# Field-pair kernel: later duo transposes, gathers spread over the quads, and the index load moved to the GpSimd queue

A Trainium2 kernel in raw Bass, reviewed for correctness before it was run.

## The reference

~~~python
import numpy as np
import jax
import jax.numpy as jnp
def _softmax(x, axis=-1):
    return jax.nn.softmax(x, axis=axis)
def _gelu(x):
    return jax.nn.gelu(x, approximate=True)
def _silu(x):
    return jax.nn.silu(x)
def _sigmoid(x):
    return jax.nn.sigmoid(x)
def _layernorm(x, axis=-1, eps=1e-05):
    m = jnp.mean(x, axis=axis, keepdims=True)
    v = jnp.var(x, axis=axis, keepdims=True)
    return (x - m) / jnp.sqrt(v + eps)
def _scatter_add(tgt, idx, src, axis=0):
    return tgt.at[idx].add(src)
def _segment_sum(src, seg, n):
    return jax.ops.segment_sum(src, seg, n)
kernel_name = 'mk_dlrm_tower_d1_rec_r8_851d7a'
def setup_inputs(seed: int=0):
    np.random.seed(seed)
    _w = jnp.asarray
    def _rec_inputs():
        import jax
        import jax.numpy as jnp
        _tk = jax.random.key(seed)
        dense_ctx = jax.random.normal(jax.random.fold_in(_tk, 190), (2048, 16), jnp.float32)
        ids = jnp.stack([jax.random.randint(jax.random.fold_in(_tk, 200 + f), (2048,), 0, v, jnp.int32) for f, v in enumerate([1000, 12500, 1250, 1250, 125000, 12500, 12500, 1000, 125000, 12500, 1000, 1000, 1000, 125000, 1000, 1250, 1250, 12500, 1000, 1250, 1000, 1000, 1250, 12500, 1250, 12500, 12500, 1000, 1250, 1000, 1000, 1000, 1000, 1000, 1000, 1000, 1000, 1000, 1000, 1000])], axis=1)
        tbl_0 = 0.05 * jax.random.normal(jax.random.fold_in(_tk, 500 + 0), (1000, 64), jnp.float32)
        tbl_1 = 0.05 * jax.random.normal(jax.random.fold_in(_tk, 500 + 1), (12500, 64), jnp.float32)
        tbl_2 = 0.05 * jax.random.normal(jax.random.fold_in(_tk, 500 + 2), (1250, 64), jnp.float32)
        tbl_3 = 0.05 * jax.random.normal(jax.random.fold_in(_tk, 500 + 3), (1250, 64), jnp.float32)
        tbl_4 = 0.05 * jax.random.normal(jax.random.fold_in(_tk, 500 + 4), (125000, 64), jnp.float32)
        tbl_5 = 0.05 * jax.random.normal(jax.random.fold_in(_tk, 500 + 5), (12500, 64), jnp.float32)
        tbl_6 = 0.05 * jax.random.normal(jax.random.fold_in(_tk, 500 + 6), (12500, 64), jnp.float32)
        tbl_7 = 0.05 * jax.random.normal(jax.random.fold_in(_tk, 500 + 7), (1000, 64), jnp.float32)
        tbl_8 = 0.05 * jax.random.normal(jax.random.fold_in(_tk, 500 + 8), (125000, 64), jnp.float32)
        tbl_9 = 0.05 * jax.random.normal(jax.random.fold_in(_tk, 500 + 9), (12500, 64), jnp.float32)
        tbl_10 = 0.05 * jax.random.normal(jax.random.fold_in(_tk, 500 + 10), (1000, 64), jnp.float32)
        tbl_11 = 0.05 * jax.random.normal(jax.random.fold_in(_tk, 500 + 11), (1000, 64), jnp.float32)
        tbl_12 = 0.05 * jax.random.normal(jax.random.fold_in(_tk, 500 + 12), (1000, 64), jnp.float32)
        tbl_13 = 0.05 * jax.random.normal(jax.random.fold_in(_tk, 500 + 13), (125000, 64), jnp.float32)
        tbl_14 = 0.05 * jax.random.normal(jax.random.fold_in(_tk, 500 + 14), (1000, 64), jnp.float32)
        tbl_15 = 0.05 * jax.random.normal(jax.random.fold_in(_tk, 500 + 15), (1250, 64), jnp.float32)
        tbl_16 = 0.05 * jax.random.normal(jax.random.fold_in(_tk, 500 + 16), (1250, 64), jnp.float32)
        tbl_17 = 0.05 * jax.random.normal(jax.random.fold_in(_tk, 500 + 17), (12500, 64), jnp.float32)
        tbl_18 = 0.05 * jax.random.normal(jax.random.fold_in(_tk, 500 + 18), (1000, 64), jnp.float32)
        tbl_19 = 0.05 * jax.random.normal(jax.random.fold_in(_tk, 500 + 19), (1250, 64), jnp.float32)
        tbl_20 = 0.05 * jax.random.normal(jax.random.fold_in(_tk, 500 + 20), (1000, 64), jnp.float32)
        tbl_21 = 0.05 * jax.random.normal(jax.random.fold_in(_tk, 500 + 21), (1000, 64), jnp.float32)
        tbl_22 = 0.05 * jax.random.normal(jax.random.fold_in(_tk, 500 + 22), (1250, 64), jnp.float32)
        tbl_23 = 0.05 * jax.random.normal(jax.random.fold_in(_tk, 500 + 23), (12500, 64), jnp.float32)
        tbl_24 = 0.05 * jax.random.normal(jax.random.fold_in(_tk, 500 + 24), (1250, 64), jnp.float32)
        tbl_25 = 0.05 * jax.random.normal(jax.random.fold_in(_tk, 500 + 25), (12500, 64), jnp.float32)
        tbl_26 = 0.05 * jax.random.normal(jax.random.fold_in(_tk, 500 + 26), (12500, 64), jnp.float32)
        tbl_27 = 0.05 * jax.random.normal(jax.random.fold_in(_tk, 500 + 27), (1000, 64), jnp.float32)
        tbl_28 = 0.05 * jax.random.normal(jax.random.fold_in(_tk, 500 + 28), (1250, 64), jnp.float32)
        tbl_29 = 0.05 * jax.random.normal(jax.random.fold_in(_tk, 500 + 29), (1000, 64), jnp.float32)
        tbl_30 = 0.05 * jax.random.normal(jax.random.fold_in(_tk, 500 + 30), (1000, 64), jnp.float32)
        tbl_31 = 0.05 * jax.random.normal(jax.random.fold_in(_tk, 500 + 31), (1000, 64), jnp.float32)
        tbl_32 = 0.05 * jax.random.normal(jax.random.fold_in(_tk, 500 + 32), (1000, 64), jnp.float32)
        tbl_33 = 0.05 * jax.random.normal(jax.random.fold_in(_tk, 500 + 33), (1000, 64), jnp.float32)
        tbl_34 = 0.05 * jax.random.normal(jax.random.fold_in(_tk, 500 + 34), (1000, 64), jnp.float32)
        tbl_35 = 0.05 * jax.random.normal(jax.random.fold_in(_tk, 500 + 35), (1000, 64), jnp.float32)
        tbl_36 = 0.05 * jax.random.normal(jax.random.fold_in(_tk, 500 + 36), (1000, 64), jnp.float32)
        tbl_37 = 0.05 * jax.random.normal(jax.random.fold_in(_tk, 500 + 37), (1000, 64), jnp.float32)
        tbl_38 = 0.05 * jax.random.normal(jax.random.fold_in(_tk, 500 + 38), (1000, 64), jnp.float32)
        tbl_39 = 0.05 * jax.random.normal(jax.random.fold_in(_tk, 500 + 39), (1000, 64), jnp.float32)
        _rk = jax.random.fold_in(_tk, 7)
        W_top1 = 0.0354441 * jax.random.normal(jax.random.fold_in(_tk, 801), (796, 512), jnp.float32)
        W_top2 = 0.0441942 * jax.random.normal(jax.random.fold_in(_tk, 802), (512, 256), jnp.float32)
        W_top3 = 0.0625 * jax.random.normal(jax.random.fold_in(_tk, 803), (256, 1), jnp.float32)
        b_top1 = jnp.zeros((512,), jnp.float32)
        b_top2 = jnp.zeros((256,), jnp.float32)
        return (dense_ctx, ids, tbl_0, tbl_1, tbl_2, tbl_3, tbl_4, tbl_5, tbl_6, tbl_7, tbl_8, tbl_9, tbl_10, tbl_11, tbl_12, tbl_13, tbl_14, tbl_15, tbl_16, tbl_17, tbl_18, tbl_19, tbl_20, tbl_21, tbl_22, tbl_23, tbl_24, tbl_25, tbl_26, tbl_27, tbl_28, tbl_29, tbl_30, tbl_31, tbl_32, tbl_33, tbl_34, tbl_35, tbl_36, tbl_37, tbl_38, tbl_39, W_top1, b_top1, W_top2, b_top2, W_top3)
    dense_ctx, ids, tbl_0, tbl_1, tbl_2, tbl_3, tbl_4, tbl_5, tbl_6, tbl_7, tbl_8, tbl_9, tbl_10, tbl_11, tbl_12, tbl_13, tbl_14, tbl_15, tbl_16, tbl_17, tbl_18, tbl_19, tbl_20, tbl_21, tbl_22, tbl_23, tbl_24, tbl_25, tbl_26, tbl_27, tbl_28, tbl_29, tbl_30, tbl_31, tbl_32, tbl_33, tbl_34, tbl_35, tbl_36, tbl_37, tbl_38, tbl_39, W_top1, b_top1, W_top2, b_top2, W_top3 = _rec_inputs()
    def _L0_rec_setup():
        import jax, jax.numpy as jnp
        import numpy as np
        B, N, E = (1024, 40, 64)
        P = N * (N - 1) // 2
        def _pair_indices(n):
            row, col = ([], [])
            for i in range(n - 1):
                for j in range(i + 1, n):
                    row.append(i)
                    col.append(j)
            return (np.asarray(row), np.asarray(col))
        key = jax.random.key(seed)
        k1, k2 = jax.random.split(key)
        inputs = jax.random.normal(k1, (B, N, E), dtype=jnp.float32)
        std = float(np.sqrt(2.0 / (E + E)))
        param = jax.random.normal(k2, (E, P, E), dtype=jnp.float32) * std
        return {'inputs': inputs, 'param': param}
    _L0_rec_all = _L0_rec_setup()
    _L0_rec_in = {k: v for k, v in _L0_rec_all.items() if k in ('param',)}
    del _L0_rec_all
    return {'dense_ctx': dense_ctx, 'ids': ids, 'tbl_0': tbl_0, 'tbl_1': tbl_1, 'tbl_2': tbl_2, 'tbl_3': tbl_3, 'tbl_4': tbl_4, 'tbl_5': tbl_5, 'tbl_6': tbl_6, 'tbl_7': tbl_7, 'tbl_8': tbl_8, 'tbl_9': tbl_9, 'tbl_10': tbl_10, 'tbl_11': tbl_11, 'tbl_12': tbl_12, 'tbl_13': tbl_13, 'tbl_14': tbl_14, 'tbl_15': tbl_15, 'tbl_16': tbl_16, 'tbl_17': tbl_17, 'tbl_18': tbl_18, 'tbl_19': tbl_19, 'tbl_20': tbl_20, 'tbl_21': tbl_21, 'tbl_22': tbl_22, 'tbl_23': tbl_23, 'tbl_24': tbl_24, 'tbl_25': tbl_25, 'tbl_26': tbl_26, 'tbl_27': tbl_27, 'tbl_28': tbl_28, 'tbl_29': tbl_29, 'tbl_30': tbl_30, 'tbl_31': tbl_31, 'tbl_32': tbl_32, 'tbl_33': tbl_33, 'tbl_34': tbl_34, 'tbl_35': tbl_35, 'tbl_36': tbl_36, 'tbl_37': tbl_37, 'tbl_38': tbl_38, 'tbl_39': tbl_39, 'W_top1': W_top1, 'b_top1': b_top1, 'W_top2': W_top2, 'b_top2': b_top2, 'W_top3': W_top3, 'L0_rec_param': _L0_rec_in['param']}
def reference(dense_ctx, ids, tbl_0, tbl_1, tbl_2, tbl_3, tbl_4, tbl_5, tbl_6, tbl_7, tbl_8, tbl_9, tbl_10, tbl_11, tbl_12, tbl_13, tbl_14, tbl_15, tbl_16, tbl_17, tbl_18, tbl_19, tbl_20, tbl_21, tbl_22, tbl_23, tbl_24, tbl_25, tbl_26, tbl_27, tbl_28, tbl_29, tbl_30, tbl_31, tbl_32, tbl_33, tbl_34, tbl_35, tbl_36, tbl_37, tbl_38, tbl_39, W_top1, b_top1, W_top2, b_top2, W_top3, L0_rec_param):
    import jax
    import jax.numpy as jnp
    def _L0_rec_ref(inputs, param):
        import jax, jax.numpy as jnp
        import numpy as np
        B, N, E = (1024, 40, 64)
        P = N * (N - 1) // 2
        def _pair_indices(n):
            row, col = ([], [])
            for i in range(n - 1):
                for j in range(i + 1, n):
                    row.append(i)
                    col.append(j)
            return (np.asarray(row), np.asarray(col))
        n = inputs.shape[1]
        rowidx, colidx = _pair_indices(n)
        p = inputs[:, rowidx]
        q = inputs[:, colidx]
        out = jnp.einsum('bie,fie,bif->bi', p, param, q)
        return out[:, None, :]
    e = jnp.stack([tbl_0[ids[:, 0]], tbl_1[ids[:, 1]], tbl_2[ids[:, 2]], tbl_3[ids[:, 3]], tbl_4[ids[:, 4]], tbl_5[ids[:, 5]], tbl_6[ids[:, 6]], tbl_7[ids[:, 7]], tbl_8[ids[:, 8]], tbl_9[ids[:, 9]], tbl_10[ids[:, 10]], tbl_11[ids[:, 11]], tbl_12[ids[:, 12]], tbl_13[ids[:, 13]], tbl_14[ids[:, 14]], tbl_15[ids[:, 15]], tbl_16[ids[:, 16]], tbl_17[ids[:, 17]], tbl_18[ids[:, 18]], tbl_19[ids[:, 19]], tbl_20[ids[:, 20]], tbl_21[ids[:, 21]], tbl_22[ids[:, 22]], tbl_23[ids[:, 23]], tbl_24[ids[:, 24]], tbl_25[ids[:, 25]], tbl_26[ids[:, 26]], tbl_27[ids[:, 27]], tbl_28[ids[:, 28]], tbl_29[ids[:, 29]], tbl_30[ids[:, 30]], tbl_31[ids[:, 31]], tbl_32[ids[:, 32]], tbl_33[ids[:, 33]], tbl_34[ids[:, 34]], tbl_35[ids[:, 35]], tbl_36[ids[:, 36]], tbl_37[ids[:, 37]], tbl_38[ids[:, 38]], tbl_39[ids[:, 39]]], axis=1)
    z = _L0_rec_ref(e, L0_rec_param)
    z = z.reshape(z.shape[0], -1)
    h = jnp.concatenate([z, dense_ctx], axis=1)
    h = jnp.maximum(h @ W_top1 + b_top1, 0.0)
    h = jnp.maximum(h @ W_top2 + b_top2, 0.0)
    y = h @ W_top3
    return y
_drawn_inputs = setup_inputs
def setup_inputs(seed=0):
    import zlib
    import numpy as np
    out = dict(_drawn_inputs(seed))
    spreads = {'b_top1': (0.0, 0.1), 'b_top2': (0.0, 0.1)}
    factors = {}
    for name, (base, spread) in spreads.items():
        noise = np.random.default_rng([zlib.crc32(name.encode()), seed]).standard_normal(out[name].shape)
        drawn = base * np.exp(spread * noise) if base else spread * noise
        out[name] = jnp.asarray(drawn.astype(out[name].dtype))
    for name, factor in factors.items():
        out[name] = (out[name] * factor).astype(out[name].dtype)
    return out
~~~

## The kernel before

This version passed the check below.

~~~python
from contextlib import ExitStack
import concourse.bass as bass
import numpy as np
from concourse import mybir
F32 = mybir.dt.float32
F32R = mybir.dt.float32r
I32 = mybir.dt.int32
ALU = mybir.AluOpType
ACT = mybir.ActivationFunctionType
P = 128
FIELDS = 40
E = 64
B = 2048
CHUNK = 1024
CHUNKS = B // CHUNK
SUB = 512
SUBS = CHUNK // SUB
BT = CHUNK // P
DENSE = 16
H1, H2 = 512, 256
DUOS = FIELDS // 2
TILES = [(c, k) for c in range(1, FIELDS) for k in range((c + 1) // 2)]
NT = len(TILES)
FIRST = {k * k: k for k in range(DUOS)}
QUAD = 4
NQ = NT // QUAD
SLOTS = P // QUAD // 2
NG = -(-NQ // SLOTS)
DENSE_ROW = 2 * (NQ - (NG - 1) * SLOTS)
assert NT == DUOS * DUOS and NQ * QUAD == NT and DENSE_ROW + DENSE <= 32
Y = 3
PROD = 2 * QUAD
STAGE = 4
AHEAD = 2
RAW = 2
SPLIT = 2
ITEMS = [("duo", 0)]
for _t in range(NT):
    ITEMS.append(("tile", _t))
    if _t in FIRST and FIRST[_t] + 1 < DUOS:
        ITEMS.append(("duo", FIRST[_t] + 1))
NI = len(ITEMS)
STEPS = [("h1", s, m) for s in range(SUBS) for m in range(H1 // P)]
STEPS += [("h2", s, m) for s in range(SUBS) for m in range(H2 // P)]
STEPS += [("y", s, 0) for s in range(SUBS)]
MLP = len(STEPS)
def pair_index(r, c):
    return r * (2 * FIELDS - 1 - r) // 2 + c - r - 1
def fm_mlp_kernel(nc, dense_t, ids_t, tables, param_q, W1g, b1t, W2t, b2t, W3t, out):
    out_v = out.rearrange("(a n) o -> a (n o)", n=SUB)
    with ExitStack() as ctx:
        def sb(name, shape, dt=F32):
            return ctx.enter_context(nc.sbuf_tensor(name, shape, dt))
        def sem(name):
            return ctx.enter_context(nc.semaphore(name))
        ident = sb("ident", [P, P])
        sel = sb("sel", [P, SLOTS * 32])
        idx = sb("idx", [P, FIELDS, BT], I32)
        stage = sb("stage", [P, STAGE, BT, 2 * E])
        emb_t = sb("emb_t", [P, DUOS, CHUNK])
        cols = sb("cols", [P, 2, 2, CHUNK], F32R)
        raw = sb("raw", [P, RAW, QUAD * P])
        w_hi = sb("w_hi", [P, SPLIT, QUAD * P], F32R)
        w_lo = sb("w_lo", [P, SPLIT, QUAD * P], F32R)
        prod = sb("prod", [P, PROD, CHUNK])
        z = sb("z", [P, NG, CHUNK])
        W1 = sb("W1", [P, NG, H1])
        W2 = sb("W2", [P, H1 // P, H2])
        W3 = sb("W3", [P, H2 // P])
        b1 = sb("b1", [P, H1 // P])
        b2 = sb("b2", [P, H2 // P])
        h1 = prod[:, 0:4, :].rearrange("p (s a) (b n) -> p s (a b) n", s=SUBS, n=SUB)
        h2 = prod[:, 4:6, :].rearrange("p s (b n) -> p s b n", n=SUB)
        y_out = z[0:1, 0, :].rearrange("p (s n) -> p s n", n=SUB)
        ring = ctx.enter_context(nc.psum_tensor("ring", [P, Y, CHUNK], F32))
        z_ps = ctx.enter_context(nc.psum_tensor("z_ps", [P, CHUNK], F32))
        consts_loaded = sem("consts_loaded")
        consts_made = sem("consts_made")
        ident_zero = sem("ident_zero")
        sel_zero = sem("sel_zero")
        idx_loaded = sem("idx_loaded")
        gathered = [sem(f"gathered{i}") for i in range(STAGE)]
        slot_taken = sem("slot_taken")
        cols_hi = sem("cols_hi")
        raw_loaded = [sem(f"raw_loaded{i}") for i in range(RAW)]
        hi_ready = sem("hi_ready")
        lo_ready = sem("lo_ready")
        item_ready = sem("item_ready")
        item_done = sem("item_done")
        quad_summed = sem("quad_summed")
        z_saved = sem("z_saved")
        dense_loaded = sem("dense_loaded")
        mlp_ready = sem("mlp_ready")
        mlp_used = sem("mlp_used")
        stored = sem("stored")
        output_left = sem("output_left")
        block = ctx.enter_context(nc.Block())
        item_at = {x: i for i, x in enumerate(ITEMS)}
        def items_to(c, kind, n):
            return c * NI + (item_at[kind, n] + 1 if n >= 0 else 0) + 1
        def quads_to(c, q):
            return c * NQ + max(q + 1, 0) + 1
        def mlp_to(c, step):
            return c * MLP + STEPS.index(step) + 2
        @block.sync
        def _(sp):
            sp.dma_start(b1[:], b1t).then_inc(consts_loaded, 16)
            sp.dma_start(b2[:], b2t).then_inc(consts_loaded, 16)
            sp.dma_start(W3[:], W3t).then_inc(consts_loaded, 16)
            sp.dma_start(W1[:], W1g).then_inc(consts_loaded, 16)
            sp.dma_start(W2[:], W2t).then_inc(consts_loaded, 16)
            sp.sem_inc(output_left, 1)
            with sp.Fori(0, CHUNKS) as c:
                sp.wait_ge(item_ready, items_to(c, "duo", -1))
                sp.dma_start(idx[:], ids_t[bass.ds(c, 1)].rearrange("a p f t -> (a p) f t")).then_inc(idx_loaded, 16)
                for q in range(NQ):
                    sp.wait_ge(hi_ready, quads_to(c, q - RAW))
                    sp.wait_ge(lo_ready, quads_to(c, q - RAW))
                    for h in range(2):
                        sp.dma_start(raw[E * h : E * h + E, q % RAW, :], param_q[q]).then_inc(raw_loaded[q % RAW], 16)
                sp.wait_ge(z_saved, (c + 1) * NG + 1)
                sp.dma_start(
                    z[DENSE_ROW : DENSE_ROW + DENSE, NG - 1, :], dense_t[:, bass.ds(c * CHUNK, CHUNK)]
                ).then_inc(dense_loaded, 16)
                for s in range(SUBS):
                    sp.wait_ge(mlp_used, mlp_to(c, ("y", s, 0)))
                    sp.dma_start(out_v[bass.ds(c * SUBS + s, 1), :], y_out[:, s, :]).then_inc(stored, 16)
                sp.wait_ge(stored, 16 * SUBS * (c + 1))
                sp.sem_inc(output_left, 1)
        @block.gpsimd
        def _(pool):
            pool.memset(ident[:], 0.0).then_inc(ident_zero, 1)
            pool.wait_ge(ident_zero, 1)
            pool.affine_select(
                out=ident[:], in_=ident[:], compare_op=ALU.not_equal, fill=1.0, base=0, pattern=[[-1, P]],
                channel_multiplier=1,
            ).then_inc(consts_made, 1)
            def gather(c, k):
                if k == 0:
                    pool.wait_ge(idx_loaded, (c + 1) * 16)
                pool.wait_ge(item_ready, items_to(c, "duo", k - STAGE))
                pool.sem_inc(slot_taken, 1)
                for t in range(BT):
                    for h in range(2):
                        f = 2 * k + h
                        pool.indirect_dma_start(
                            stage[:, k % STAGE, t, E * h : E * h + E], None, tables[f],
                            bass.IndirectOffsetOnAxis(ap=idx[:, f, t : t + 1], axis=0),
                        ).then_inc(gathered[k % STAGE], 16)
            def low_part(c, q):
                pool.wait_ge(hi_ready, quads_to(c, q))
                pool.wait_ge(item_ready, items_to(c, "tile", QUAD * (q - SPLIT) + QUAD - 1))
                pool.tensor_tensor(
                    w_lo[:, q % SPLIT, :], raw[:, q % RAW, :], w_hi[:, q % SPLIT, :], ALU.subtract
                ).then_inc(lo_ready, 1)
            pool.sem_inc(lo_ready, 1)
            with pool.Fori(0, CHUNKS) as c:
                k = 0
                for q in range(NQ):
                    while k < DUOS and (k - AHEAD) * abs(k - AHEAD) < QUAD * (q + 1):
                        gather(c, k)
                        k += 1
                    low_part(c, q)
        @block.scalar
        def _(act):
            def high_part(c, q):
                act.wait_ge(raw_loaded[q % RAW], 32 * (c * (NQ // RAW) + q // RAW + 1))
                act.wait_ge(item_ready, items_to(c, "tile", QUAD * (q - SPLIT) + QUAD - 1))
                act.activation(w_hi[:, q % SPLIT, :], raw[:, q % RAW, :], ACT.Copy).then_inc(hi_ready, 1)
            def split_cols(c, k):
                i = item_at["duo", k]
                act.wait_ge(item_ready, items_to(c, "duo", k))
                act.activation(emb_t[:, k, :], ring[:, i % Y, :], ACT.Copy)
                act.activation(cols[0:E, k % 2, 0, :], ring[0:E, i % Y, :], ACT.Copy)
                act.activation(cols[E:P, k % 2, 1, :], ring[E:P, i % Y, :], ACT.Copy).then_inc(cols_hi, 1)
            def save_z(c, g):
                act.wait_ge(quad_summed, quads_to(c, min(SLOTS * (g + 1), NQ) - 1))
                if g == 0:
                    act.wait_ge(output_left, c + 1)
                act.activation(z[:, g, :], z_ps[:, :], ACT.Copy).then_inc(z_saved, 1)
            act.sem_inc(hi_ready, 1)
            act.sem_inc(z_saved, 1)
            act.sem_inc(mlp_used, 1)
            with act.Fori(0, CHUNKS) as c:
                high_part(c, 0)
                split_cols(c, 0)
                for q in range(NQ):
                    if q + 1 < NQ:
                        high_part(c, q + 1)
                    if q >= 2 and (q - 2) % SLOTS == SLOTS - 1:
                        save_z(c, (q - 2) // SLOTS)
                    for t in range(QUAD * q, QUAD * q + QUAD):
                        if t in FIRST and FIRST[t] + 1 < DUOS:
                            split_cols(c, FIRST[t] + 1)
                save_z(c, NG - 1)
                act.wait_ge(consts_loaded, 16 * 5)
                for n, (layer, s, m) in enumerate(STEPS):
                    act.wait_ge(mlp_ready, c * MLP + n + 1)
                    if layer == "h1":
                        act.activation(
                            h1[:, s, m, :], ring[:, m // 2, SUB * (m % 2) : SUB * (m % 2) + SUB], ACT.Relu,
                            bias=b1[:, m : m + 1],
                        ).then_inc(mlp_used, 1)
                    elif layer == "h2":
                        act.activation(
                            h2[:, s, m, :], ring[:, 2, SUB * m : SUB * m + SUB], ACT.Relu, bias=b2[:, m : m + 1]
                        ).then_inc(mlp_used, 1)
                    else:
                        act.activation(y_out[:, s, :], z_ps[0:1, SUB * s : SUB * s + SUB], ACT.Copy).then_inc(
                            mlp_used, 1
                        )
        @block.vector
        def _(dve):
            dve.memset(sel[:], 0.0).then_inc(sel_zero, 1)
            dve.wait_ge(sel_zero, 1)
            dve.memset(sel[0:E, 0 :: 34], 1.0).then_inc(consts_made, 1)
            dve.memset(sel[E:P, 1 :: 34], 1.0).then_inc(consts_made, 1)
            dve.sem_inc(item_done, 1)
            with dve.Fori(0, CHUNKS) as c:
                for i, (kind, n) in enumerate(ITEMS):
                    dve.wait_ge(item_ready, items_to(c, kind, n))
                    if kind == "duo":
                        dve.wait_ge(cols_hi, c * DUOS + n + 1)
                        dve.tensor_tensor(
                            cols[E:P, n % 2, 0, :], ring[0:E, i % Y, :], cols[0:E, n % 2, 0, :], ALU.subtract
                        )
                        dve.tensor_tensor(
                            cols[0:E, n % 2, 1, :], ring[E:P, i % Y, :], cols[E:P, n % 2, 1, :], ALU.subtract
                        ).then_inc(item_done, 1)
                        continue
                    dve.wait_ge(quad_summed, quads_to(c, (n - PROD) // QUAD))
                    dve.tensor_tensor(
                        prod[:, n % PROD, :], ring[:, i % Y, :], emb_t[:, TILES[n][1], :], ALU.mult
                    ).then_inc(item_done, 1)
        @block.tensor
        def _(pe):
            pe.wait_ge(consts_made, 3)
            def slot_free(c, i):
                if i >= Y:
                    pe.wait_ge(item_done, items_to(c, *ITEMS[i - Y]))
            def transpose_duo(c, k):
                i = item_at["duo", k]
                pe.wait_ge(gathered[k % STAGE], 16 * 2 * BT * (c * (DUOS // STAGE) + k // STAGE + 1))
                slot_free(c, i)
                for t in range(BT):
                    mm = pe.transpose(ring[:, i % Y, P * t : P * t + P], stage[:, k % STAGE, t, :], ident[:])
                mm.then_inc(item_ready, 1)
            def multiply(c, t):
                i = item_at["tile", t]
                col, _ = TILES[t]
                q, j = divmod(t, QUAD)
                if t in FIRST:
                    pe.wait_ge(item_done, items_to(c, "duo", FIRST[t]))
                if j == 0:
                    pe.wait_ge(lo_ready, quads_to(c, q))
                slot_free(c, i)
                for w in (w_lo, w_hi):
                    for s in range(SUBS):
                        mm = pe.matmul(
                            ring[:, i % Y, SUB * s : SUB * s + SUB], w[:, q % SPLIT, P * j : P * j + P],
                            cols[:, col // 2 % 2, col % 2, SUB * s : SUB * s + SUB],
                            start=(w is w_lo), stop=(w is w_hi),
                        )
                mm.then_inc(item_ready, 1)
            def sum_products(c, q):
                pe.wait_ge(item_done, items_to(c, "tile", QUAD * q + QUAD - 1))
                g, slot = divmod(q, SLOTS)
                if slot == 0:
                    pe.wait_ge(z_saved, c * NG + g + 1)
                last = slot == SLOTS - 1 or q == NQ - 1
                for s in range(SUBS):
                    for j in range(QUAD):
                        mm = pe.matmul(
                            z_ps[32 * j : 32 * j + 32, SUB * s : SUB * s + SUB], sel[:, 32 * slot : 32 * slot + 32],
                            prod[:, (QUAD * q + j) % PROD, SUB * s : SUB * s + SUB], start=(slot == 0), stop=last,
                        )
                mm.then_inc(quad_summed, 1)
            def mlp(c):
                pe.wait_ge(consts_loaded, 16 * 5)
                pe.wait_ge(z_saved, (c + 1) * NG + 1)
                pe.wait_ge(dense_loaded, (c + 1) * 16)
                for n, (layer, s, m) in enumerate(STEPS):
                    if layer == "h1":
                        if s:
                            pe.wait_ge(mlp_used, mlp_to(c, ("h1", s - 1, m)))
                        for g in range(NG):
                            mm = pe.matmul(
                                ring[:, m // 2, SUB * (m % 2) : SUB * (m % 2) + SUB], W1[:, g, P * m : P * m + P],
                                z[:, g, SUB * s : SUB * s + SUB], start=(g == 0), stop=(g == NG - 1),
                            )
                    elif layer == "h2":
                        before = ("h2", s - 1, m) if s else ("h1", s, H1 // P - 1)
                        pe.wait_ge(mlp_used, mlp_to(c, before))
                        for g in range(H1 // P):
                            mm = pe.matmul(
                                ring[:, 2, SUB * m : SUB * m + SUB], W2[:, g, P * m : P * m + P], h1[:, s, g, :],
                                start=(g == 0), stop=(g == H1 // P - 1),
                            )
                    else:
                        pe.wait_ge(mlp_used, mlp_to(c, ("h2", s, H2 // P - 1)))
                        for g in range(H2 // P):
                            mm = pe.matmul(
                                z_ps[0:1, SUB * s : SUB * s + SUB], W3[:, g : g + 1], h2[:, s, g, :],
                                start=(g == 0), stop=(g == H2 // P - 1),
                            )
                    mm.then_inc(mlp_ready, 1)
            pe.sem_inc(item_ready, 1)
            pe.sem_inc(quad_summed, 1)
            with pe.Fori(0, CHUNKS) as c:
                pe.wait_ge(mlp_used, c * MLP + 1)
                transpose_duo(c, 0)
                for q in range(NQ):
                    for t in range(QUAD * q, QUAD * q + QUAD):
                        multiply(c, t)
                        if t in FIRST and FIRST[t] + 1 < DUOS:
                            transpose_duo(c, FIRST[t] + 1)
                    if q:
                        sum_products(c, q - 1)
                sum_products(c, NQ - 1)
                mlp(c)
def kernel(**inputs):
    import concourse.bacc as bacc
    from concourse.bass_utils import run_bass_kernel_spmd
    nc = bacc.Bacc("TRN2", target_bir_lowering=False, num_devices=1)
    W = {k: np.asarray(v) for k, v in inputs.items()}
    param = W["L0_rec_param"]
    param_q = np.zeros((NQ, E, QUAD, 2, E), param.dtype)
    W1g = np.zeros((P, NG, H1), W["W_top1"].dtype)
    for t, (c, k) in enumerate(TILES):
        q, j = divmod(t, QUAD)
        g, slot = divmod(q, SLOTS)
        for h in range(2):
            r = 2 * k + h
            if r < c:
                param_q[q, :, j, h] = param[:, pair_index(r, c)]
                W1g[32 * j + 2 * slot + h, g] = W["W_top1"][pair_index(r, c)]
    W1g[DENSE_ROW : DENSE_ROW + DENSE, NG - 1] = W["W_top1"][-DENSE:]
    arrays = {
        "dense_t": np.ascontiguousarray(W["dense_ctx"].T),
        "ids_t": np.ascontiguousarray(W["ids"].reshape(CHUNKS, BT, P, FIELDS).transpose(0, 2, 3, 1)),
        "param_q": param_q.reshape(NQ, E, QUAD * P),
        "W1g": W1g,
        "b1t": np.ascontiguousarray(W["b_top1"].reshape(H1 // P, P).T),
        "W2t": np.ascontiguousarray(W["W_top2"].reshape(H1 // P, P, H2).transpose(1, 0, 2)),
        "b2t": np.ascontiguousarray(W["b_top2"].reshape(H2 // P, P).T),
        "W3t": np.ascontiguousarray(W["W_top3"].reshape(H2 // P, P).T),
    }
    for f in range(FIELDS):
        arrays[f"tbl_{f}"] = np.ascontiguousarray(W[f"tbl_{f}"])
    ap = {
        name: nc.dram_tensor(name, a.shape, mybir.dt.from_np(a.dtype), kind="ExternalInput").ap()
        for name, a in arrays.items()
    }
    out = nc.dram_tensor("out", (B, 1), F32, kind="ExternalOutput").ap()
    tables = [ap[f"tbl_{f}"] for f in range(FIELDS)]
    fm_mlp_kernel(
        nc, ap["dense_t"], ap["ids_t"], tables, ap["param_q"], ap["W1g"], ap["b1t"], ap["W2t"], ap["b2t"], ap["W3t"],
        out,
    )
    r = run_bass_kernel_spmd(nc, [arrays], core_ids=[0])
    return r.results[0]["out"]
~~~

## The change

The change paces the embedding work more evenly through a chunk. Each duo from 4 on is now transposed `LEAD` tiles before its first use instead of right after the previous duo's first tile, with the positions held in `AFTER`. GpSimd issues only the gathers that the coming quad requires before `low_part`, then up to `GATHERS` more after it, so that the low halves of the weights are not held up behind long bursts of indirect DMAs. The index load moves from the sync queue to the GpSimd queue, so the next chunk's gathers can begin while the current chunk is still in its MLP.

~~~diff
--- before.py
+++ after.py
@@ -30,17 +30,21 @@
 assert NT == DUOS * DUOS and NQ * QUAD == NT and DENSE_ROW + DENSE <= 32
 Y = 3
 PROD = 2 * QUAD
 STAGE = 4
-AHEAD = 2
+GATHERS = 4
 RAW = 2
 SPLIT = 2
+LEAD = 5
+AFTER = {max(k * k, (k + 1) * (k + 1) - LEAD): k + 1 for k in range(DUOS - 1)}
 ITEMS = [("duo", 0)]
 for _t in range(NT):
     ITEMS.append(("tile", _t))
-    if _t in FIRST and FIRST[_t] + 1 < DUOS:
-        ITEMS.append(("duo", FIRST[_t] + 1))
+    if _t in AFTER:
+        ITEMS.append(("duo", AFTER[_t]))
 NI = len(ITEMS)
+def duos_at(t):
+    return 1 + sum(a <= t for a in AFTER) if t >= 0 else 0
 STEPS = [("h1", s, m) for s in range(SUBS) for m in range(H1 // P)]
 STEPS += [("h2", s, m) for s in range(SUBS) for m in range(H2 // P)]
 STEPS += [("y", s, 0) for s in range(SUBS)]
 MLP = len(STEPS)
@@ -79,9 +83,9 @@
         ident_zero = sem("ident_zero")
         sel_zero = sem("sel_zero")
         idx_loaded = sem("idx_loaded")
         gathered = [sem(f"gathered{i}") for i in range(STAGE)]
-        slot_taken = sem("slot_taken")
+        pool_waited = sem("pool_waited")
         cols_hi = sem("cols_hi")
         raw_loaded = [sem(f"raw_loaded{i}") for i in range(RAW)]
         hi_ready = sem("hi_ready")
         lo_ready = sem("lo_ready")
@@ -110,10 +114,8 @@
             sp.dma_start(W1[:], W1g).then_inc(consts_loaded, 16)
             sp.dma_start(W2[:], W2t).then_inc(consts_loaded, 16)
             sp.sem_inc(output_left, 1)
             with sp.Fori(0, CHUNKS) as c:
-                sp.wait_ge(item_ready, items_to(c, "duo", -1))
-                sp.dma_start(idx[:], ids_t[bass.ds(c, 1)].rearrange("a p f t -> (a p) f t")).then_inc(idx_loaded, 16)
                 for q in range(NQ):
                     sp.wait_ge(hi_ready, quads_to(c, q - RAW))
                     sp.wait_ge(lo_ready, quads_to(c, q - RAW))
                     for h in range(2):
@@ -134,34 +136,43 @@
             pool.affine_select(
                 out=ident[:], in_=ident[:], compare_op=ALU.not_equal, fill=1.0, base=0, pattern=[[-1, P]],
                 channel_multiplier=1,
             ).then_inc(consts_made, 1)
-            def gather(c, k):
-                if k == 0:
-                    pool.wait_ge(idx_loaded, (c + 1) * 16)
-                pool.wait_ge(item_ready, items_to(c, "duo", k - STAGE))
-                pool.sem_inc(slot_taken, 1)
-                for t in range(BT):
-                    for h in range(2):
-                        f = 2 * k + h
-                        pool.indirect_dma_start(
-                            stage[:, k % STAGE, t, E * h : E * h + E], None, tables[f],
-                            bass.IndirectOffsetOnAxis(ap=idx[:, f, t : t + 1], axis=0),
-                        ).then_inc(gathered[k % STAGE], 16)
+            def load_indices(c):
+                pool.wait_ge(item_ready, items_to(c, "duo", -1))
+                pool.sem_inc(pool_waited, 1)
+                pool.dma_start(idx[:], ids_t[bass.ds(c, 1)].rearrange("a p f t -> (a p) f t")).then_inc(idx_loaded, 16)
+                pool.wait_ge(idx_loaded, (c + 1) * 16)
+                pool.sem_inc(pool_waited, 1)
+            def gather(c, n):
+                k, f, t = n // (2 * BT), n // BT, n % BT
+                if n % (2 * BT) == 0:
+                    pool.wait_ge(item_ready, items_to(c, "duo", k - STAGE))
+                    pool.sem_inc(pool_waited, 1)
+                pool.indirect_dma_start(
+                    stage[:, k % STAGE, t, E * (f % 2) : E * (f % 2) + E], None, tables[f],
+                    bass.IndirectOffsetOnAxis(ap=idx[:, f, t : t + 1], axis=0),
+                ).then_inc(gathered[k % STAGE], 16)
             def low_part(c, q):
                 pool.wait_ge(hi_ready, quads_to(c, q))
                 pool.wait_ge(item_ready, items_to(c, "tile", QUAD * (q - SPLIT) + QUAD - 1))
                 pool.tensor_tensor(
                     w_lo[:, q % SPLIT, :], raw[:, q % RAW, :], w_hi[:, q % SPLIT, :], ALU.subtract
                 ).then_inc(lo_ready, 1)
             pool.sem_inc(lo_ready, 1)
             with pool.Fori(0, CHUNKS) as c:
-                k = 0
+                load_indices(c)
+                done = 0
                 for q in range(NQ):
-                    while k < DUOS and (k - AHEAD) * abs(k - AHEAD) < QUAD * (q + 1):
-                        gather(c, k)
-                        k += 1
+                    needed, allowed = 2 * BT * duos_at(QUAD * q + QUAD - 1), 2 * BT * (duos_at(QUAD * q - 1) + STAGE)
+                    upto = max(needed, min(allowed, done + GATHERS, 2 * BT * DUOS))
+                    for n in range(done, needed):
+                        gather(c, n)
                     low_part(c, q)
+                    for n in range(max(done, needed), upto):
+                        gather(c, n)
+                    done = upto
+                assert done == 2 * BT * DUOS
         @block.scalar
         def _(act):
             def high_part(c, q):
                 act.wait_ge(raw_loaded[q % RAW], 32 * (c * (NQ // RAW) + q // RAW + 1))
@@ -189,10 +200,10 @@
                         high_part(c, q + 1)
                     if q >= 2 and (q - 2) % SLOTS == SLOTS - 1:
                         save_z(c, (q - 2) // SLOTS)
                     for t in range(QUAD * q, QUAD * q + QUAD):
-                        if t in FIRST and FIRST[t] + 1 < DUOS:
-                            split_cols(c, FIRST[t] + 1)
+                        if t in AFTER:
+                            split_cols(c, AFTER[t])
                 save_z(c, NG - 1)
                 act.wait_ge(consts_loaded, 16 * 5)
                 for n, (layer, s, m) in enumerate(STEPS):
                     act.wait_ge(mlp_ready, c * MLP + n + 1)
@@ -311,10 +322,10 @@
                 transpose_duo(c, 0)
                 for q in range(NQ):
                     for t in range(QUAD * q, QUAD * q + QUAD):
                         multiply(c, t)
-                        if t in FIRST and FIRST[t] + 1 < DUOS:
-                            transpose_duo(c, FIRST[t] + 1)
+                        if t in AFTER:
+                            transpose_duo(c, AFTER[t])
                     if q:
                         sum_products(c, q - 1)
                 sum_products(c, NQ - 1)
                 mlp(c)
~~~

## The check

The check is the build for the chip, then a run in the instruction-level simulator with its race detector on. The run must end, and the outputs must be finite and agree with the reference within bounds. The ways it can end:

A. it passes
B. a data race: two accesses to the same memory (SBUF, PSUM or DRAM) that nothing orders, a PSUM bank conflict among them
C. a semaphore race: a wait that different increments can meet, or an increment or clear that is not ordered with a wait and can change what the wait sees
D. deadlock or hang: instructions wait on each other for ever, whether the build finds the cycle, the simulator stops, or the run times out
E. NaN or inf turns up in an output or on the way
F. wrong values: finite, but they differ from the reference by more than the check allows
G. a read of memory that was never written or still holds another tile's data, or an access out of bounds
H. the build refuses the kernel: no space, an operand or instruction that the hardware rules do not allow, or a check of the builder such as low-precision accumulation
I. the chip stops the program with an error

## The review, before the run

**Transpose positions and `cols`.** `AFTER` has the keys 0, 1, 4, 11, 20, 31, 44, …, 356, all distinct, giving duos 1 to 19. Duo k is first used as a column at tile k², where `pe.wait_ge(item_done, items_to(c, "duo", FIRST[t]))` stands. Each duo k sits at or before tile k²-1, so the awaited item precedes the wait.

The `max(k * k, …)` keeps duo k+1 after tile k². Every tile that reads `cols[:, (k+1) % 2]` for duo k-1 is therefore earlier in PE order. ACT and DVE both wait for that duo's `item_ready`, which closes the write-after-read. `emb_t[:, k]` is first read in tiles from k² on, after DVE has waited on `cols_hi`.

**Ring and PSUM.** All engines take `i` from the same rebuilt `ITEMS`, and NI stays 420. `slot_free` waits for item i-3. DVE finishes a duo only after `cols_hi`, so ACT's reads of that slot are covered. A slot is 4 KiB, two whole banks, so neighbouring items share no bank under the Trainium skill's PSUM page.

**Stage buffers.** `gather` waits for duo k-4 at `n % (2 * BT) == 0`. The other 15 gathers of that duo follow in GpSimd program order, even when `low_part` falls between them. The decoding holds: n = 319 gives k = 19, f = 39, t = 7.

Each duo adds 16·16 = 256 to `gathered[k % STAGE]`, and PE waits for 256·(5c + k//4 + 1). Increments for duo k+4 cannot start until PE has passed duo k's wait, so no partial count can satisfy a wait. The Trainium skill's DMA page warns about exactly that sharing.

**GpSimd order, the likeliest deadlock.** Quad q needs `lo_ready(q)`, so any gather wait before `low_part(q)` may rely only on duos transposed in quads up to q-1.
- q=0 issues 48 gathers for duos 0–2, with no real slot wait.
- q=1 issues up to 64.
- q=2 issues up to 80; duo 4 waits for duo 0.
- q=5 issues 88–95 before `low_part`.
- q=7 issues 100–111.
- q=14 issues 136–143.

`needed` grows by at most one duo per quad after q=0, far inside the four slots. The optional gathers stop at `duos_at(QUAD * q - 1) + STAGE`, so their slot wait names a duo from an earlier quad. The cap binds at q=55 (304). The count reaches 320 at q=59, so the assert holds. `upto` never falls below `done`.

**ACT, DVE and sync cycles.** ACT's `high_part(c, q+1)` needs raw data released by `lo_ready(q-1)` and tiles of quad q-1, all available before quad q's `split_cols`. `save_z` at iteration q needs the sum of quad q-2, which PE issues after quad q-1. DVE in quad q needs only that same sum. No cycle appears.

**Index load, the place that deserves the least trust.** For c=1 it waits for `item_ready` ≥ 421. That means every chunk-0 transpose is done, hence every chunk-0 gather has landed, so overwriting `idx` and `stage` is safe even during the MLP. `pool.wait_ge(idx_loaded, (c + 1) * 16)` expects 16, then 32, from one DMA per chunk, before any gather. At c=0 it waits for PE's initial increment, which needs `consts_made` = 3. GpSimd issues its share before the loop. The load is int32 to int32 with a dynamic slice on GpSimd's own loop register; nothing shown forbids it there.

**Sync queue without its old wait.** Raw loads in chunk 1 still wait for `hi_ready` and `lo_ready` ≥ 101, so both `raw` slots are free. The dense and output transfers keep their waits.

**Others.** `pool_waited` only counts and nobody waits on it. The semaphore count, SBUF use, matmul flags, dtypes and arithmetic are unchanged. `low_part` keeps both its waits, so `raw`, `w_hi` and `w_lo` are ordered as before.

Chances: A 88, B 3, C 2, D 3, E 0.5, F 1, G 0.5, H 1.5, I 0.5.

Forecast: A

## The result

The version passed the check.

## Why

The run settles that the changed version built, ended, raised no race and matched the reference. What follows is read from the code, and each slip described is not run.

**One item order for every engine.** `ITEMS` is rebuilt from `AFTER`. PE, ACT and DVE all take their positions from it, through `if t in AFTER:` or through `item_at`. Had ACT kept the `FIRST` test, its split of duo 7 would have stayed in quad 9 (tile 36). PE now transposes duo 7 after tile 44, the first tile of quad 11. In ACT's order that split precedes `high_part` for quad 11. In PE's order the wait for `lo_ready` of quad 11 precedes the duo 7 transpose. ACT would wait for PE and PE, through GpSimd, for ACT: a deadlock.

**Reuse of `cols`.** Duo k+1 overwrites the half used by duo k-1, whose last column tile is k²-1. `max(k * k, (k + 1) * (k + 1) - LEAD)` keeps the transpose after tile k², and ACT and DVE wait for that transpose's `item_ready`. With `LEAD` at 5 the floor changes only the first two keys, from -4 and -1 to 0 and 1. Without it those two duos would be missing from `ITEMS`, and the lookup in `item_at` would fail. With a lead of 12 and the floor dropped for duo 5 alone, duo 5 would follow tile 13 while tiles 14 and 15 still read duo 3 from the same half.

**Gathers that must come before `low_part`.** `for n in range(done, needed):` issues whatever gathers are still missing for the duos transposed by the end of quad q. With only the paced loop, GpSimd would issue 4 of duo 0's 16 gathers, then reach `low_part` for quad 1 and wait for `hi_ready`. ACT runs `split_cols(c, 0)` before `high_part` for quad 1, and PE's transpose of duo 0 waits for 256 on `gathered`, which could reach only 64. That is a deadlock.

**Gathers issued early.** The cap `2 * BT * (duos_at(QUAD * q - 1) + STAGE)` lets the paced gathers wait only for duos from earlier quads. With `GATHERS` at 4 it trims one step, 308 to 304 at q=55. Without it GpSimd would there wait for duo 15, transposed after tile 220 in quad 55, whose `low_part` is already issued; by reading, that is a stall and not a deadlock.

A burst of 16 without the cap would break. The count would reach 176 after q=8, so q=9 would open duo 11 and wait for duo 7. GpSimd's `low_part` for quad 10 comes after that wait. PE's wait for quad 10 comes before it transposes duo 7 in quad 11.

**Index load.** In the second trip `pool.wait_ge(item_ready, items_to(c, "duo", -1))` asks for 421, the initial 1 plus all 420 items. The old indices are already safe before that: `low_part` at q=99 waits for tile 391, which follows duo 19's transpose after tile 356. The wait that the gathers cannot do without is `pool.wait_ge(idx_loaded, (c + 1) * 16)`. Without it the first trip's gathers could read `idx` before the load lands.

**Counts.** Each duo still adds 16·16 = 256 to its semaphore, and a slot's next duo starts only after the previous transpose. Removing sync's old wait costs nothing, since its raw loads keep their `hi_ready` and `lo_ready` waits.

The pass does not show whether the version is faster, nor what the unread `pool_waited` increments are for.

## On a chip

A simulator pass leaves open the timing and how the real GpSimd descriptor rings take up to 48 indirect DMAs issued in a row at q=0. The Trainium skill's page "Debugging Trainium Hangs" lists too many descriptors on the Pool queue as a cause of hangs. From the code, the old version issued 64 gathers at that point, so the change shortens this burst; nothing shown is a chip run of either version.

## The review in hindsight

The review was right, and the step that decided it was setting the rule for GpSimd's order: a gather wait ahead of `low_part(q)` may rely only on duos transposed up to quad q-1. It then tested that rule with `needed` and `allowed` at a handful of quads, leaving out q=11, which issues gathers 124–127 before its `low_part`. Its counts hold on recounting: 48, 64 and 80 for the first three quads, the binding cap of 304 at q=55, and 320 at q=59.

The place it trusted least, the index load, is held more firmly than it said. It rested the reuse of `idx` on the 421 wait alone. The last `low_part` of the trip already waits for a tile after the final duo's transpose. The review also did not say that the cap trims only one step at the present `GATHERS`, so its value lies mostly in larger settings. Neither point affects the forecast.

## What to carry to other kernels

When prefetch work is spread among other work on one in-order queue, list for each queue position which later item its wait depends on, and check that this item needs nothing that the same queue issues further down. Recount the pacing with real numbers up to the last item, because a cap may bind only once. When a step moves to another place in a shared item order, check that every engine that counts items takes the new position from the same table. When a load moves to another queue, check both ends: the readers of the old data and the wait before the first use of the new.
